# A change to a kernel

A Trainium2 kernel in raw Bass. Each change is traced through the code before it is run; then its result is given, and at the end why.

## The inputs

From the reference program:

~~~python
kernel_name = 'mk_adj_resnorm_d1_adj_512_05374a'
_drawn_inputs = setup_inputs
def setup_inputs(seed: int = 0):
    np.random.seed(seed)
    _w = jnp.asarray
    def _rec_inputs():
        import jax
        import jax.numpy as jnp
        _gk = jax.random.key(seed)
        x = -0.0002928 + 1 * jax.random.normal(jax.random.fold_in(_gk, 1), (8, 2048, 512), jnp.float32)
        _w = (1.0 + jnp.arange(2048, dtype=jnp.float32)) ** -0.5
        _w = _w / _w.mean()
        _pij = jnp.clip(0.0078125 * _w[:, None] * _w[None, :], 0.0, 1.0)
        _a = jax.random.uniform(jax.random.fold_in(_gk, 2), (8, 2048, 2048)) < _pij
        adj = _a.astype(jnp.int32)
        return x, adj
    x, adj = _rec_inputs()
    def _L0_gnn_setup():
        import jax, jax.numpy as jnp
        import numpy as np
        NEG_INF = -9000000000000000.0
        ALPHA = 0.2
        key = jax.random.key(seed)
        k1, k2, k3, k4, k5 = jax.random.split(key, 5)
        B, N, F_in, F_out, H = (4, 2048, 512, 64, 8)
        x = jax.random.normal(k1, (B, N, F_in), dtype=jnp.float32)
        adj = jax.random.randint(k2, (B, N, N), 0, 2, dtype=jnp.int32)
        W = jax.random.normal(k3, (H, F_in, F_out), dtype=jnp.float32) * (1.0 / np.sqrt(F_in))
        a1 = jax.random.normal(k4, (H, F_out), dtype=jnp.float32) * (1.0 / np.sqrt(2 * F_out))
        a2 = jax.random.normal(k5, (H, F_out), dtype=jnp.float32) * (1.0 / np.sqrt(2 * F_out))
        return {'x': x, 'adj': adj, 'W': W, 'a1': a1, 'a2': a2}
    _L0_gnn_all = _L0_gnn_setup()
    _L0_gnn_in = {k: v for k, v in _L0_gnn_all.items() if k in ('W', 'a1', 'a2', )}
    del _L0_gnn_all
    return {
        "x": x,
        "adj": adj,
        "L0_gnn_W": _L0_gnn_in["W"],
        "L0_gnn_a1": _L0_gnn_in["a1"],
        "L0_gnn_a2": _L0_gnn_in["a2"],
    }
def setup_inputs(seed=0):
    import zlib
    import numpy as np
    out = dict(_drawn_inputs(seed))
    spreads = {}
    factors = {}
    for name, (base, spread) in spreads.items():
        noise = np.random.default_rng([zlib.crc32(name.encode()), seed]).standard_normal(out[name].shape)
        drawn = base * np.exp(spread * noise) if base else spread * noise
        out[name] = jnp.asarray(drawn.astype(out[name].dtype))
    for name, factor in factors.items():
        out[name] = (out[name] * factor).astype(out[name].dtype)
    return out
~~~

## The kernel

This version passes the check below. Parts that the changes do not touch are left out, as marked.

~~~python
from contextlib import ExitStack
import concourse.bass as bass
from concourse import mybir
P = 128
ALU = mybir.AluOpType
ACT = mybir.ActivationFunctionType
AX = mybir.AxisListType
F32 = mybir.dt.float32
F16 = mybir.dt.float16
BF16 = mybir.dt.bfloat16
FP8 = mybir.dt.float8e4
FP8_WIDE = mybir.dt.float8e5
U32 = mybir.dt.uint32
I32 = mybir.dt.int32
RMAX = bass.bass_isa.ReduceOp.max
SLOPE = 0.2
EPS_LN = 1e-5
SPLIT_TOP = 2.0 ** 14
TINY = 2.0 ** -80
STEEP = 2.0 ** 100
STEP_UP = 2.0 ** 15
BLK = 512
QUADS = 2
DVE_SLOTS = {1: {0: (7,), 1: ()}, 2: {0: (7,), 1: (7,)}, 3: {0: (6, 7), 1: (7,)}}
CUTS_EARLY = {0: (0, 1)}
CUTS_LATE = {0: (2, 3, 4, 5, 6, 7)}
CUTS = ((0, 1), (2,), (3,), (4,), (5,), (6,), (7,), ())
def cuts_of(k, h):
    if k == 0:
        return CUTS_EARLY.get(h, ()), CUTS_LATE.get(h, ())
    return CUTS[h], ()
def gat_kernel(nc, x, adj, W, a1, a2, out):
    B, N, F = x.shape
    H, _, O = W.shape
    O1 = O + 1
    FC = F // P
    JC = N // P
    IT = BLK // P
    KB = N // BLK
    JQ = JC // QUADS
    JH = JC // 2
    assert F == H * O == 512 and KB % 2 == 0 and H == 2 * IT == 8 and JC == IT * KB and FC == 4
    PIECES = 2 * IT
    UNITS = KB * H
    NBLK = B * KB
    TILE_UNIT = [3 * i // 2 for i in range(JC)]
    LOAD_UNIT = [max(v - 1, 0) for v in TILE_UNIT]
    XSUM_UNIT, S_UNIT, STURN_UNIT, STAT_UNIT = 24, 25, 27, 28
    H_BANKS = (7, 6, 2)
    def dve_slots(unit):
        k, h = divmod((unit - 2) % UNITS, H)
        if unit in (0, 1) or k * H + h == STAT_UNIT:
            return DVE_SLOTS[1]
        if (k and h in (2, 3)) or k * H + h in (0, STAT_UNIT + 1):
            return DVE_SLOTS[2]
        return DVE_SLOTS[3]
    FIRST = 6
    LOW = 32
    PARTS = 3
    S1_ROWS = PARTS * KB * H
    x_tiles = x.rearrange("b (c p e) f -> (b c) e p f", p=P, e=2)
    adj_tiles = adj.rearrange("b (c p e) j -> (b c) e p j", p=P, e=2)
    x_blocks = x.rearrange("b (k c p e) f -> (b k) p c (e f)", k=KB, p=P, e=2)
    out_blocks = out.rearrange("b (k c p e) f -> (b k) p c (e f)", k=KB, p=P, e=2)
    s1_rows = nc.dram_tensor("s1_rows", [(NBLK + KB) * H, BLK], F32, kind="Internal").ap()
    with ExitStack() as ctx:
        def sb(name, shape, dt):
            return ctx.enter_context(nc.sbuf_tensor(name, shape, dt))
        start = {}
        def sem(name, free=None):
            s = ctx.enter_context(nc.semaphore(name))
            start[s] = 0 if free is None else free + 1
            return s
        def at(signal, count):
            return count + start[signal]
        ps = ctx.enter_context(nc.psum_tensor("ps", [P, 8, 512], F32))
        BANK_S1 = 4
        BANK_X = 6
        BANK_MEAN = 6
        BANK_SUM = 7
        BANK_PARTS = 7
        b_both = sb("b_both", [P, JC, H, 2, O1], F16)
        b_hi, b_lo = b_both[:, :, :, 0, :], b_both[:, :, :, 1, :]
        d_hi = sb("d_hi", [P, JC, H, O1], F16)
        d_lo = sb("d_lo", [P, JC, H, O1], F16)
        maskT = [sb(f"maskT{i}", [P, JC // 2, 2 * BLK], FP8) for i in range(2)]
        m_pos = [sb(f"m_pos{i}", [P, JC // 2, 2 * BLK], FP8) for i in range(2)]
# ... lines 88 to 108 left out
        r_row = sb("r_row", [P, JC, H], F32)
        e_b = sb("e_b", [P, JC, H], F32)
        e_d = sb("e_d", [P, JC, H], F32)
        k_b = sb("k_b", [P, JC, H], F32)
        k_d = sb("k_d", [P, JC, H], F32)
        xmax = sb("xmax", [P, JC], F32)
        stat = sb("stat", [P, H + 1], F32)
        stat_all = sb("stat_all", [P, H + 1], F32)
        w_norm = sb("w_norm", [P, 1], F32)
        bound = sb("bound", [P, 1], F32)
        bound_next = sb("bound_next", [P, 1], F32)
        bound_inv = sb("bound_inv", [P, 1], F32)
        kappa = sb("kappa", [P, 1], F32)
        kappa_mean = sb("kappa_mean", [P, 1], F32)
        prod = sb("prod", [P, 512], F32)
        prod_d = sb("prod_d", [P, 512], F32)
        x_sum = sb("x_sum", [P, F], F32)
        mean_f = sb("mean_f", [P, H, O1], F32)
        mean_part = sb("mean_part", [P, H, O1], F16)
        mean_next = sb("mean_next", [P, H, O1], F16)
        mean = sb("mean", [P, H, O1], F16)
        neg_part = sb("neg_part", [P, IT, O1], F32)
        total = [sb(f"total{i}", [P, IT, O1], F32) for i in range(2)]
        den_inv = [sb(f"den_inv{i}", [P, IT], F32) for i in range(2)]
        den_scaled = [sb(f"den_scaled{i}", [P, IT], F32) for i in range(2)]
        ln_stats = sb("ln_stats", [P, IT, 6], F32)
        ln_mv = sb("ln_mv", [P, IT, 2], F32)
        ln_var = sb("ln_var", [P, IT], F32)
        minus_half = sb("minus_half", [P, IT], F32)
        ln_rstd = sb("ln_rstd", [P, IT], F32)
        ident = sb("ident", [P, P], F32)
        ones = sb("ones", [P, P], F32)
        tiny_bf = sb("tiny_bf", [P, P], BF16)
        w_loaded = sem("w_loaded")
        a_loaded = sem("a_loaded")
        adj_loaded = [sem(f"adj_loaded{i}") for i in range(2)]
        x_loaded = [sem(f"x_loaded{i}") for i in range(2)]
        first_loaded = [sem(f"first_loaded{i}") for i in range(FIRST)]
        s1_stored = sem("s1_stored")
        s1_loaded = [sem(f"s1_loaded{i}") for i in range(2)]
        out_stored = sem("out_stored", free=16)
        consts_made = sem("consts_made")
# ... lines 151 to 174 left out
        exp_made = sem("exp_made")
# ... lines 176 to 189 left out
        r_row_made = sem("r_row_made")
# ... lines 191 to 198 left out
        neg_made = sem("neg_made", free=1)
        pos_read = sem("pos_read", free=0)
        neg_read = sem("neg_read", free=1)
        unit_done = sem("unit_done", free=1)
        pos_summed = sem("pos_summed", free=1)
        total_made = sem("total_made")
        den_inverted = sem("den_inverted")
        den_made = sem("den_made")
# ... lines 207 to 212 left out
        y_normed = sem("y_normed")
        waited = {e.engine: sem(f"waited_{n}") for n, e in (("sp", nc.sync), ("pe", nc.tensor), ("act", nc.scalar),
                                                            ("dve", nc.vector), ("pool", nc.gpsimd))}
        def words(ap):
            return ap.bitcast(U32)
        def pairs(ap):
            return ap.bitcast(BF16)
        S = 2 * O1
        def slot(bank, it):
            return ps[:, bank + it // 2, it % 2 * S:(it % 2 + 1) * S]
        def slots(bank):
            return ps[:, bank:bank + 2, 0:2 * S].rearrange("p k (t l c) -> p k t c l", t=2, l=2)
        def first_x(i):
            if i % FIRST < 2:
                return x_in[i % FIRST][:]
            return m_neg[0][:].rearrange("p c i -> p (c i)").bitcast(F32)[:, (i % FIRST - 2) * F:(i % FIRST - 1) * F]
        def chunk(tile, j, i0, n):
            return tile[:, j // 2, 2 * i0 + j % 2:2 * (i0 + n):2]
        block = ctx.enter_context(nc.Block())
        @block.sync
        def _(sp):
            def load_s1(u, slot):
                sp.wait_ge(step_dve, at(step_dve, u - 1))
                sp.dma_start(s1_bc[slot][:], s1_rows[bass.ds(u, 1), :].rearrange("a n -> (a n)").partition_broadcast(P)
                             ).then_inc(s1_loaded[slot], 16)
            def load_piece(q, slot, pair, odd):
                sp.wait_ge(adj_cut, at(adj_cut, q - 1))
                sp.dma_start(adj_in[slot][:],
                             adj_tiles[bass.ds(pair, 1), odd, :, slot * JH * P:(slot + 1) * JH * P].rearrange("a p j -> (a p) j")
                             ).then_inc(adj_loaded[slot], 16)
            def turn_piece(q, slot, buf, it):
                sp.wait_ge(adj_cut, at(adj_cut, q + 1))
                sp.sem_inc(waited[sp.engine], 1)
                sp.dma_start_transpose(pairs(maskT[buf][:, slot * JH // 2:(slot + 1) * JH // 2, 2 * it * P:2 * (it + 1) * P]),
                                       pairs(adj_cut8[slot][:])).then_inc(piece_turned[slot], 16)
            def load_x(xi, slot, pair):
                sp.wait_ge(x_turned, at(x_turned, xi - 1))
                sp.wait_ge(x_maxed, at(x_maxed, xi - 1))
                sp.dma_start(x_in[slot][:], x_tiles[bass.ds(pair, 1), slot].rearrange("a p f -> (a p) f")
                             ).then_inc(x_loaded[slot], 16)
            def store_s1(n):
                sp.wait_ge(sT_copied, n + 1)
                for k in range(KB):
                    sp.dma_start(s1_rows[bass.ds((n * KB + k) * H, H), :], sT[32 * k:32 * k + H, :]
                                 ).then_inc(s1_stored, 16)
            def store_block(g, par):
                sp.wait_ge(y_normed, g + 1)
                sp.dma_start(out_blocks[bass.ds((g + NBLK) % NBLK, 1)].rearrange("a p c f -> (a p) c f"),
                             y[par][:].rearrange("p (c e) f -> p c (e f)", e=2)).then_inc(out_stored, 16)
            sp.sem_inc(out_stored, start[out_stored])
            for slot in range(2):
                sp.sem_inc(piece_turned[slot], start[piece_turned[slot]])
            for i in range(JC):
                if i >= FIRST:
# ... lines 267 to 288 left out
            with nc.Fori(0, B, engines=[sp.engine], hint_back_edge=True) as b:
                for k in range(KB):
                    g = b * KB + k
                    for h in range(H):
                        unit = k * H + h
                        u = g * H + h
                        if unit == 2:
                            with sp.If(b > 0):
                                store_block(g - 1, 1)
                        if unit == UNITS - 2:
                            sp.wait_ge(s1_stored, 16 * KB * (b + 2))
                        load_s1(u + 2, h % 2)
                        for t in range(JC):
                            if LOAD_UNIT[t] == unit == 0:
                                load_x(JC * (b + 1) + t, t % 2, ((b + 1) * (JC // 2) + t // 2) % (NBLK * IT // 2))
                        for i in cuts_of(k, h)[0] + cuts_of(k, h)[1]:
                            sp.wait_ge(neg_made, at(neg_made, H * g))
                            sp.sem_inc(waited[sp.engine], 1)
                            turn_piece(PIECES * (g + 1) + i, i % 2, (k + 1) % 2, i // 2)
                            load_piece(PIECES * (g + 1) + i + 2, i % 2,
                                       ((g + 1) * (IT // 2) + (i + 2) // 4) % (NBLK * IT // 2), (i + 2) // 2 % 2)
                        for t in range(JC):
                            if LOAD_UNIT[t] == unit > 0:
                                load_x(JC * (b + 1) + t, t % 2, ((b + 1) * (JC // 2) + t // 2) % (NBLK * IT // 2))
                        if unit == STURN_UNIT + 1:
                            store_s1(b + 1)
                        if h == 5:
                            if k:
                                store_block(g - 1, (k - 1) % 2)
            store_block(NBLK - 1, 1)
            sp.wait_ge(out_stored, at(out_stored, 16 * NBLK))
            for slot in range(2):
                sp.wait_ge(adj_loaded[slot], 16 * ((NBLK + 1) * IT + 1))
                sp.wait_ge(piece_turned[slot], at(piece_turned[slot], 16 * (NBLK + 1) * IT))
                sp.wait_ge(x_loaded[slot], 16 * NBLK * IT // 2)
                sp.wait_ge(s1_loaded[slot], 16 * (B * UNITS // 2 + 1))
        @block.tensor
        def _(pe):
            def turn_x(xi, tile, loaded, nth, slot):
                pe.wait_ge(xT_copied, at(xT_copied, xi - 1))
                pe.wait_ge(loaded, 16 * (nth + 1))
                for fc in range(FC):
                    mm = pe.transpose(ps[:, BANK_X + slot, fc * P:(fc + 1) * P],
                                      tile[:, fc * P:(fc + 1) * P], ident[:])
                mm.then_inc(x_turned, 1)
            def turn_x_sum(n):
                if type(n) is int:
                    pe.wait_ge(x_added, at(x_added, JC))
                else:
                    pe.wait_ge(x_summed, 16 * JC * n)
                pe.wait_ge(xT_copied, at(xT_copied, JC * (n + 1)))
                for fc in range(FC):
                    mm = pe.matmul(ps[:, BANK_SUM, fc:fc + 1], x_sum[:, fc * P:(fc + 1) * P], ones[:, 0:1],
                                   start=True, stop=True)
                mm.then_inc(x_sum_turned, 1)
            def sum_scores(n):
                pe.wait_ge(xT_copied, at(xT_copied, JC * (n + 1)))
                for fc in range(FC):
                    for k in range(KB):
                        mm = pe.matmul(ps[32 * k:32 * (k + 1), BANK_X, :], wa[:, fc, :], xT[:, fc, k * BLK:(k + 1) * BLK],
                                       start=(fc == 0), stop=(fc == FC - 1))
                mm.then_inc(sT_summed, 1)
            def turn_s1(n):
                pe.wait_ge(s1_cut, 4 * (n + 1))
                for t in range(IT):
                    mm = pe.matmul(ps[0:S1_ROWS, BANK_PARTS, t * P:(t + 1) * P],
                                   s1_parts[:, t, :, :, :].rearrange("p a k h -> p (a k h)"), ident_bf[:], start=True, stop=True)
                mm.then_inc(s1_turned, 1)
            def spread_s1(unit):
                pe.matmul(ps[:, BANK_S1 + unit % 2, :], s1_pick[:, unit:unit + 1].to_broadcast([S1_ROWS, P]), s1_T[:],
                          start=True, stop=True).then_inc(s1_spread, 1)
            def turn_scores(n):
                pe.wait_ge(sT_copied, n + 1)
                pe.wait_ge(x_sum_spread, n + 1)
                for t in range(IT):
                    mm = pe.transpose(ps[:, BANK_X + 1, t * P:(t + 1) * P], sT[:, t * P:(t + 1) * P], ident[:])
                mm.then_inc(s_turned, 1)
            def mean_h(n):
                pe.wait_ge(x_sum_spread, n + 1)
                for fc in range(FC):
                    mm = pe.matmul(ps[:, BANK_MEAN, :], prod[:, fc * P:(fc + 1) * P], W_sb[:, fc, :],
                                   start=(fc == 0), stop=(fc == FC - 1))
                mm.then_inc(h_mean_summed, 1)
# ... lines 372 to 392 left out
            with nc.Fori(0, B, engines=[pe.engine], hint_back_edge=True) as b:
                for jc in range(JC):
# ... lines 395 to 398 left out
                    if jc == 2:
                        pe.wait_ge(neg_read, at(neg_read, b * UNITS - 1))
                    if jc >= 3:
                        pe.wait_ge(hi_d_made, b * JC + jc - 2)
# ... lines 403 to 406 left out
                for k in range(KB):
                    g = b * KB + k
                    for h in range(H):
# ... lines 410 to 412 left out
                        if unit == 0:
                            pe.wait_ge(mean_made, b + 1)
                            pe.wait_ge(lo_made, at(lo_made, 2 * JC * b + JC - 1))
                            pe.sem_inc(waited[pe.engine], 1)
                        pe.wait_ge(pos_read, at(pos_read, u))
                        pe.sem_inc(waited[pe.engine], 1)
                        for qd in range(QUADS):
                            pe.wait_ge(pos_made, at(pos_made, QUADS * u + qd + 1))
                            pe.sem_inc(waited[pe.engine], 1)
                            if unit == 0 and qd:
                                pe.wait_ge(lo_made, at(lo_made, 2 * JC * (b + 1) - 7))
                                pe.sem_inc(waited[pe.engine], 1)
                            for it in range(IT):
                                acc = slot(0, it)
                                for j in range(qd * JQ, (qd + 1) * JQ):
                                    if unit == 0 and it == 0 and j >= JC - 3:
                                        pe.wait_ge(lo_made, at(lo_made, 2 * JC * b + 2 * j + 1))
                                        pe.sem_inc(waited[pe.engine], 1)
                                    mask = chunk(m_pos[hp], j, it * P, P).bitcast(FP8_WIDE)
                                    mm = pe.matmul(acc, mask, b_both[:, j, h, :, :], start=(j == 0 and it % 2 == 0),
# ... lines 433 to 453 left out
                        pe.wait_ge(neg_made, at(neg_made, u + 1))
                        pe.sem_inc(waited[pe.engine], 1)
                        pe.wait_ge(neg_read, at(neg_read, u - 1))
                        pe.sem_inc(waited[pe.engine], 1)
                        for it in range(IT):
                            acc = ps[:, 2 + hp, it * O1:(it + 1) * O1]
# ... lines 460 to 465 left out
        def _(act):
            def cut_piece(q, slot, nth):
                act.wait_ge(adj_loaded[slot], 16 * (nth + 1))
                act.sem_inc(waited[act.engine], 1)
                act.wait_ge(piece_turned[slot], at(piece_turned[slot], 16 * nth))
                act.sem_inc(waited[act.engine], 1)
                nc.scalar.activation(adj_cut8[slot][:], adj_in[slot][:], ACT.Relu, scale=STEEP, saturate=False
                                     ).then_inc(adj_cut, 1)
            def copy_xT(xi, slot, col):
                act.wait_ge(x_turned, at(x_turned, xi + 1))
                bank = ps[:, BANK_X + slot, :].rearrange("p (c n) -> p c n", c=FC)
                nc.scalar.activation(xT[:, :, col:col + P], bank, ACT.Copy).then_inc(xT_copied, 1)
            def copy_s1(n):
                act.wait_ge(s1_turned, n + 1)
                nc.scalar.activation(s1_T[:], ps[0:S1_ROWS, BANK_PARTS, :], ACT.Copy).then_inc(s1_T_copied, 1)
            def copy_scores(n):
                act.wait_ge(sT_summed, n + 1)
                nc.scalar.activation(sT[:], ps[:, BANK_X, :], ACT.Copy).then_inc(sT_copied, 1)
            def exponentials(n):
                act.wait_ge(s_rel_made, n + 1)
                nc.scalar.activation(e_b[:], s2_rel[:], ACT.Exp)
                nc.scalar.activation(e_d[:], s2_rel[:], ACT.Exp, scale=SLOPE)
                nc.scalar.activation(r_next[:], r_in[:], ACT.Exp, scale=SLOPE - 1.0).then_inc(exp_made, 1)
            def compare(u, h, unit):
                act.wait_ge(s1_spread, u + 1)
                act.sem_inc(waited[act.engine], 1)
                act.wait_ge(neg_made, at(neg_made, u - 1))
                act.sem_inc(waited[act.engine], 1)
                act.wait_ge(pos_summed, at(pos_summed, u - 1))
                act.sem_inc(waited[act.engine], 1)
                for qd in range(QUADS):
                    for c in range(JQ):
# ... lines 498 to 518 left out
            with nc.Fori(0, B, engines=[act.engine], hint_back_edge=True) as b:
                for k in range(KB):
                    g = b * KB + k
                    for h in range(H):
# ... lines 523 to 530 left out
                        if unit == STURN_UNIT:
                            copy_scores(b + 1)
                        if unit == STAT_UNIT + 2:
                            copy_s1(b + 1)
                        if unit < UNITS - 1:
                            compare(u + 1, (h + 1) % H, unit + 1)
                        else:
                            exponentials(b + 1)
                            with act.If(b < B - 1):
                                act.wait_ge(s2_turned, b + 2)
                                act.sem_inc(waited[act.engine], 1)
                                compare(u + 1, 0, 0)
                        for i in late:
                            cut_piece(PIECES * (g + 1) + i, i % 2, (g + 1) * IT + i // 2)
        @block.vector
        def _(dve):
            V = nc.vector
            def max_x(tile, loaded, nth, col):
                dve.wait_ge(loaded, 16 * (nth + 1))
                V.tensor_reduce(xmax[:, col:col + 1], tile, AX.X, ALU.max,
                                apply_absolute_value=True).then_inc(x_maxed, 1)
            def take_pos(u, h):
                hp = h % 2
                dve.wait_ge(pos_summed, at(pos_summed, u + 1))
                dve.wait_ge(att_made, at(att_made, u - 1))
                dve.sem_inc(waited[dve.engine], 1)
                V.tensor_reduce(total[hp][:], slots(0), AX.X, ALU.add).then_inc(pos_read, 1)
            def take_neg(u, h, it0):
                hp = h % 2
                r = r_row[:, it0:it0 + IT, h:h + 1].to_broadcast([P, IT, O1])
                dve.wait_ge(unit_done, at(unit_done, u + 1))
                neg = ps[:, 2 + hp, 0:IT * O1].rearrange("p (t c) -> p t c", t=IT)
                V.tensor_tensor(neg_part[:], neg, r, ALU.mult).then_inc(neg_read, 1)
                dve.wait_ge(neg_read, at(neg_read, u + 1))
                V.tensor_tensor(total[hp][:], total[hp][:], neg_part[:], ALU.add).then_inc(total_made, 1)
                dve.wait_ge(total_made, u + 1)
                V.reciprocal(den_inv[hp][:], total[hp][:, :, O]).then_inc(den_inverted, 1)
            def ln_first_half(g, par):
                dve.wait_ge(y_made, 16 * (g + 1))
                for t in range(IT // 2):
                    V.bn_stats(ln_stats[:, t, :], y[par][:, t, :])
            def ln_statistics(g, par):
                for t in range(IT // 2, IT):
                    ins = V.bn_stats(ln_stats[:, t, :], y[par][:, t, :])
                ins.then_inc(ln_stats_made, 1)
                dve.wait_ge(ln_stats_made, g + 1)
                dve.sem_inc(waited[dve.engine], 1)
                for t in range(IT):
                    ins = V.bn_aggr(ln_mv[:, t, :], ln_stats[:, t, :])
                ins.then_inc(ln_mv_made, 1)
                dve.wait_ge(ln_mv_made, g + 1)
                V.tensor_scalar(ln_var[:], ln_mv[:, :, 1], EPS_LN, None, ALU.add).then_inc(ln_var_made, 1)
            def ln_apply(g, par):
                dve.wait_ge(ln_rstd_made, g + 1)
                for t in range(IT):
                    ins = V.tensor_scalar(y[par][:, t, :], y[par][:, t, :], ln_mv[:, t, 0:1], ln_rstd[:, t:t + 1],
                                          ALU.subtract, ALU.mult)
                ins.then_inc(y_normed, 1)
            def spread_x_sum(n):
                dve.wait_ge(x_sum_turned, n + 1)
                for fc in range(FC):
                    ins = V.tensor_scalar(prod[:, fc * P:(fc + 1) * P], ones[:], ps[:, BANK_SUM, fc:fc + 1], None,
                                          ALU.mult)
                ins.then_inc(x_sum_spread, 1)
            def score_maxima(n):
                dve.wait_ge(s_turned, n + 1)
                V.tensor_copy(s_col[:].rearrange("p (k t) s -> p t k s", t=IT),
                              ps[:, BANK_X + 1, :].rearrange("p (t k s) -> p t k s", t=IT, k=KB)[:, :, :, 0:2 * H]
                              ).then_inc(s_col_copied, 1)
                dve.wait_ge(s_col_copied, n + 1)
                dve.wait_ge(x_maxed, at(x_maxed, JC * (n + 1)))
                V.tensor_reduce(stat[:, 0:H], s_col[:, :, H:2 * H].rearrange("p j k -> p k j"), AX.X, ALU.max)
                V.tensor_reduce(stat[:, H:H + 1], xmax[:], AX.X, ALU.max).then_inc(stat_made, 1)
            def cut_s1(n):
                s1 = s_col[:].rearrange("p (k t) s -> p t k s", t=IT)[:, :, :, 0:H]
                V.tensor_copy(s1_parts[:, :, 0, :, :], s1).then_inc(s1_cut, 1)
                dve.wait_ge(s1_cut, 4 * n + 1)
                V.tensor_tensor(s1_rest[:], s1, s1_parts[:, :, 0, :, :], ALU.subtract).then_inc(s1_cut, 1)
                dve.wait_ge(s1_cut, 4 * n + 2)
                V.tensor_copy(s1_parts[:, :, 1, :, :], s1_rest[:]).then_inc(s1_cut, 1)
                dve.wait_ge(s1_cut, 4 * n + 3)
                V.tensor_tensor(s1_parts[:, :, 2, :, :], s1_rest[:], s1_parts[:, :, 1, :, :], ALU.subtract).then_inc(s1_cut, 1)
            def exponents(n):
                dve.wait_ge(stat_spread, n + 1)
                top = stat_all[:, 0:H].unsqueeze(1).to_broadcast([P, JC, H])
                V.tensor_tensor(s2_rel[:], s_col[:, :, H:2 * H], top, ALU.subtract)
                V.tensor_tensor(r_in[:], s_col[:, :, 0:H], top, ALU.add).then_inc(r_sum_made, 1)
                V.tensor_scalar(bound_next[:], stat_all[:, H:H + 1], w_norm[:, 0:1], 1e-20, ALU.mult, ALU.max
                                ).then_inc(bound_step, 1)
                dve.wait_ge(r_sum_made, n + 1)
                V.tensor_scalar(r_in[:], r_in[:], 0.0, None, ALU.max).then_inc(s_rel_made, 1)
                dve.wait_ge(bound_step, 3 * n + 1)
                V.reciprocal(bound_inv[:], bound_next[:]).then_inc(bound_step, 1)
                dve.wait_ge(bound_step, 3 * n + 2)
                V.tensor_scalar(kappa[:], bound_inv[:], SPLIT_TOP, None, ALU.mult)
                V.tensor_scalar(kappa_mean[:], bound_inv[:], SPLIT_TOP / N, None, ALU.mult
                                ).then_inc(bound_step, 1)
                dve.wait_ge(bound_step, 3 * n + 3)
            def no_edge(n):
                both = slice(0, 2 * LOW)
                dve.wait_ge(h_mean_summed, n + 1)
                V.tensor_scalar(mean_f[both, :, 0:O], ps[both, BANK_MEAN, :].rearrange("p (h o) -> p h o", h=H),
                                kappa_mean[both, 0:1], None, ALU.mult).then_inc(mean_step, 1)
                dve.wait_ge(mean_step, 2 * n + 1)
                V.tensor_copy(mean_part[both], mean_f[both]).then_inc(mean_step, 1)
                V.tensor_copy(mean_next[0:1], mean_f[0:1])
                dve.wait_ge(mean_step, 2 * n + 2)
                V.tensor_tensor(mean_next[LOW:LOW + 1], mean_f[LOW:LOW + 1], mean_part[LOW:LOW + 1], ALU.subtract
                                ).then_inc(mean_next_made, 1)
            def turn_s2(n):
                s2 = s_col[:, :, H:2 * H]
                V.tensor_scalar(s2_steep[:], s2, STEEP, None, ALU.mult)
                V.tensor_scalar(s2_neg[:], s2, -1.0, None, ALU.mult).then_inc(s2_turned, 1)
                dve.wait_ge(s2_turned, n + 1)
            def batch_start(b):
                dve.wait_ge(exp_made, b + 1)
                V.tensor_copy(r_row[:], r_next[:]).then_inc(r_row_made, 1)
                V.tensor_scalar(k_b[:], e_b[:], kappa[:, 0:1], None, ALU.mult)
                V.tensor_scalar(k_d[:], e_d[:], kappa[:, 0:1], None, ALU.mult).then_inc(k_made, 1)
                V.tensor_scalar(b_hi[:, :, :, O], e_b[:], SPLIT_TOP, None, ALU.mult)
                V.tensor_scalar(d_hi[:, :, :, O], e_d[:], SPLIT_TOP, None, ALU.mult).then_inc(den_hi_made, 1)
                dve.wait_ge(mean_next_made, b + 1)
                V.tensor_copy(mean[:], mean_next[:]).then_inc(mean_made, 1)
                dve.wait_ge(den_hi_made, b + 1)
                V.scalar_tensor_tensor(out=b_lo[:, :, :, O], in0=e_b[:], scalar=SPLIT_TOP, in1=b_hi[:, :, :, O],
                                       op0=ALU.mult, op1=ALU.subtract)
                V.scalar_tensor_tensor(out=d_lo[:, :, :, O], in0=e_d[:], scalar=SPLIT_TOP, in1=d_hi[:, :, :, O],
                                       op0=ALU.mult, op1=ALU.subtract)
                dve.wait_ge(r_row_made, b + 1)
                dve.wait_ge(k_made, b + 1)
            def split_chunk(b, jc):
                bank = ps[:, H_BANKS[jc % 3], :].rearrange("p (h o) -> p h o", h=H)
                full_b = prod[:].rearrange("p (h o) -> p h o", h=H)
                full_d = prod_d[:].rearrange("p (h o) -> p h o", h=H)
                kb = k_b[:, jc, :].unsqueeze(2).to_broadcast([P, H, O])
                kd = k_d[:, jc, :].unsqueeze(2).to_broadcast([P, H, O])
                dve.wait_ge(h_summed, b * JC + jc + 1)
                V.tensor_tensor(b_hi[:, jc, :, 0:O], bank, kb, ALU.mult)
                dve.wait_ge(lo_made, at(lo_made, 2 * JC * b + 2 * jc - 1))
                V.tensor_tensor(full_b, bank, kb, ALU.mult).then_inc(hi_b_made, 1)
                V.tensor_tensor(d_hi[:, jc, :, 0:O], bank, kd, ALU.mult)
                dve.wait_ge(lo_made, at(lo_made, 2 * JC * b + 2 * jc))
                V.tensor_tensor(full_d, bank, kd, ALU.mult).then_inc(hi_d_made, 1)
            def compare(u, h, nth, unit):
                hp = h % 2
                dve.wait_ge(neg_made, at(neg_made, u - 1))
                dve.sem_inc(waited[dve.engine], 1)
                dve.wait_ge(s1_loaded[hp], 16 * (nth + 1))
                dve.sem_inc(waited[dve.engine], 1)
                for qd, chunks in dve_slots(unit).items():
                    for c in chunks:
                        j = qd * JQ + c
                        ins = V.tensor_scalar(chunk(m_pos[hp], j, 0, BLK).bitcast(FP8_WIDE), s1_bc[hp][:], s2_neg[:, j, h:h + 1],
                                              STEP_UP, ALU.is_gt, ALU.mult, saturate=False)
                ins.then_inc(step_dve, 1)
            def make_pos(u, h, mask, qd, first_of_block=None):
                hp = h % 2
                if qd == 0:
                    if first_of_block is not None:
                        for slot in range(2):
                            dve.wait_ge(piece_turned[slot], at(piece_turned[slot], 16 * IT * (first_of_block + 1)))
                            dve.sem_inc(waited[dve.engine], 1)
                    dve.wait_ge(step_dve, at(step_dve, u + 1))
                dve.wait_ge(step_act, at(step_act, QUADS * u + qd + 1))
                js = slice(qd * JQ // 2, (qd + 1) * JQ // 2)
                V.tensor_tensor(words(m_pos[hp][:, js, :]), words(m_pos[hp][:, js, :]),
                                words(mask[:, js, :]), ALU.bitwise_and).then_inc(pos_made, 1)
            def make_neg(u, h, mask):
                hp = h % 2
                dve.wait_ge(unit_done, at(unit_done, u - 1))
                dve.wait_ge(pos_made, at(pos_made, QUADS * (u + 1)))
                V.tensor_tensor(words(m_neg[hp][:]), words(m_pos[hp][:]), words(mask[:]), ALU.bitwise_xor
                                ).then_inc(neg_made, 1)
            def make_masks(u, h, mask, first_of_block=None, before=None):
                for qd in range(QUADS):
                    make_pos(u, h, mask, qd, first_of_block)
                if before is not None:
                    take_pos(u - 1, before)
                make_neg(u, h, mask)
# ... lines 710 to 712 left out
            V.nop().then_inc(neg_made, start[neg_made])
            V.nop().then_inc(pos_read, start[pos_read])
            V.nop().then_inc(neg_read, start[neg_read])
            V.memset(tiny_bf[:], TINY).then_inc(tiny_bf_made, 1)
            dve.wait_ge(consts_made, 1)
# ... lines 718 to 721 left out
            dve.wait_ge(pick_step, 2)
            V.tensor_tensor(s1_pick[:], s1_pick[:], ident_bf[0:S1_ROWS, 2 * KB * H:3 * KB * H], ALU.add).then_inc(pick_step, 1)
            V.memset(wa[:], 0.0)
            V.memset(mean_f[:], SPLIT_TOP)
            V.memset(mean_next[:], 0.0).then_inc(setup_step, 1)
            for i in range(JC):
# ... lines 728 to 731 left out
                if 4 <= i < 8:
                    fc = i - 4
                    ins = V.scalar_tensor_tensor(out=y[0][:, fc, :], in0=W_sb[:, fc, :], scalar=-1.0, in1=W_sb[:, fc, :],
                                                 op0=ALU.mult, op1=ALU.max)
                    if fc == FC - 1:
                        ins.then_inc(w_abs_made, 1)
                if i >= 8:
                    n, fc = divmod(i - 8, FC)
                    done = 1 + 2 * (i - 8)
                    dve.wait_ge(setup_step, done)
                    V.tensor_tensor(prod[:], W_sb[:, fc, :], y[1][:, n, :], ALU.mult).then_inc(setup_step, 1)
                    dve.wait_ge(setup_step, done + 1)
                    V.tensor_reduce(wa[:, fc, n * H:(n + 1) * H], prod[:].rearrange("p (h o) -> p h o", h=H),
                                    AX.X, ALU.add).then_inc(setup_step, 1)
            dve.wait_ge(setup_step, 1 + 2 * 2 * FC)
            V.nop().then_inc(wa_made, 1)
# ... lines 748 to 756 left out
            with nc.Fori(0, B, engines=[dve.engine], hint_back_edge=True) as b:
                batch_start(b)
                for jc in range(JC):
# ... lines 760 to 764 left out
                    if jc == 6:
                        compare(b * UNITS + 1, 1, b * (UNITS // 2), 1)
                    if jc in (7, 8):
                        make_pos(b * UNITS + 1, 1, maskT[0], jc - 7)
                    if jc == 9:
                        make_neg(b * UNITS + 1, 1, maskT[0])
                    for when, work in ((11, ln_first_half), (12, ln_statistics), (14, ln_apply)):
                        if jc == when:
                            with dve.If(b > 0):
                                work(KB * b - 1, 1)
                for k in range(KB):
                    g = b * KB + k
                    for h in range(H):
                        unit = k * H + h
                        u = g * H + h
                        if unit == UNITS - 1:
                            with dve.If(b < B - 1):
                                make_masks(u + 1, 0, maskT[0], g + 1)
# ... lines 783 to 785 left out
                        elif unit > 0:
                            make_masks(u + 1, h + 1, maskT[k % 2], before=h)
                        else:
                            take_pos(u, h)
                        if unit in TILE_UNIT:
                            t = TILE_UNIT.index(unit)
                            max_x(x_in[t % 2][:], x_loaded[t % 2], b * (JC // 2) + t // 2, t)
                        if unit == XSUM_UNIT + 1:
                            spread_x_sum(b + 1)
                        if unit == STAT_UNIT:
                            score_maxima(b + 1)
                            cut_s1(b + 1)
                        if unit == STAT_UNIT + 1:
                            exponents(b + 1)
                        if unit == STAT_UNIT + 2:
                            no_edge(b + 1)
                            turn_s2(b + 1)
                            dve.sem_inc(waited[dve.engine], 1)
                        for when, work in ((1, ln_first_half), (2, ln_statistics), (3, ln_apply)):
                            if h == when and k:
                                work(g - 1, (k - 1) % 2)
                        if unit < UNITS - 2:
                            compare(u + 2, (h + 2) % H, g * (H // 2) + (h + 2) // 2, unit + 2)
                        elif unit == UNITS - 2:
                            with dve.If(b < B - 1):
                                compare(u + 2, 0, (g + 1) * (H // 2), 0)
                        take_neg(u, h, k * IT)
            ln_first_half(NBLK - 1, 1)
            ln_statistics(NBLK - 1, 1)
            ln_apply(NBLK - 1, 1)
        @block.gpsimd
        def _(pool):
            G = nc.gpsimd
            def add_first_x(i):
                pool.wait_ge(x_added, at(x_added, i))
                pool.wait_ge(first_loaded[i % FIRST], 16 * (i // FIRST + 1))
                G.tensor_tensor(x_sum[:], x_sum[:], first_x(i), ALU.add).then_inc(x_added, 1)
            def add_x(xi, t, odd, pair):
                if t > 0:
                    pool.wait_ge(x_summed, 16 * xi)
                    pool.sem_inc(waited[pool.engine], 1)
                G.dma_start(x_sum[:], x_tiles[bass.ds(pair, 1), odd].rearrange("a p f -> (a p) f"),
                            accum_op=ALU.add).then_inc(x_summed, 16)
            def clear_x_sum(n):
                pool.wait_ge(x_sum_turned, n + 1)
                pool.sem_inc(waited[pool.engine], 1)
                G.memset(x_sum[:], 0.0).then_inc(x_sum_cleared, 1)
                pool.wait_ge(x_sum_cleared, n + 1)
                pool.sem_inc(waited[pool.engine], 1)
            def spread_maxima(n):
                pool.wait_ge(stat_made, n + 1)
                pool.sem_inc(waited[pool.engine], 1)
                G.partition_all_reduce(stat_all[:], stat[:], P, RMAX).then_inc(stat_spread, 1)
            def deviation(g):
                pool.wait_ge(ln_var_made, g + 1)
                G.tensor_tensor(ln_rstd[:], ln_var[:], minus_half[:], ALU.pow).then_inc(ln_rstd_made, 1)
            def divide_unit(u, h, g, par):
                hp = h % 2
                pool.wait_ge(den_inverted, u + 1)
                G.tensor_tensor(den_scaled[hp][:], den_inv[hp][:], bound[:].to_broadcast([P, IT]), ALU.mult
                                ).then_inc(den_made, 1)
                if h == 0:
                    pool.wait_ge(out_stored, at(out_stored, 16 * (g - 1)))
                pool.wait_ge(den_made, u + 1)
                G.tensor_tensor(y[par][:, :, h * O:(h + 1) * O], total[hp][:, :, 0:O],
                                den_scaled[hp][:].unsqueeze(2).to_broadcast([P, IT, O]), ALU.mult).then_inc(att_made, 1)
            def residual(g, par):
                pool.wait_ge(att_made, at(att_made, UNITS // KB * (g + 1)))
                pool.sem_inc(waited[pool.engine], 1)
                G.dma_start(y[par][:].rearrange("p (c e) f -> p c (e f)", e=2),
                            x_blocks[bass.ds((g + NBLK) % NBLK, 1)].rearrange("a p c f -> (a p) c f"),
                            accum_op=ALU.add).then_inc(y_made, 16)
            G.memset(ones[:], 1.0)
            G.memset(minus_half[:], -0.5)
            G.memset(x_sum[:], 0.0)
            G.memset(ident[:], 0.0).then_inc(ident_step, 1)
            pool.wait_ge(ident_step, 1)
            G.affine_select(out=ident[:], in_=ident[:], compare_op=ALU.not_equal, fill=1.0, base=0,
                            pattern=[[-1, P]], channel_multiplier=1).then_inc(ident_made, 1)
            pool.wait_ge(ident_made, 1)
            G.nop().then_inc(consts_made, 1)
            G.nop().then_inc(x_added, start[x_added])
            G.nop().then_inc(att_made, start[att_made])
            G.nop().then_inc(lo_made, start[lo_made])
            for i in range(JC):
                add_first_x(i)
            clear_x_sum(0)
            spread_maxima(0)
            with nc.Fori(0, B, engines=[pool.engine], hint_back_edge=True) as b:
                pool.wait_ge(bound_step, 3 * b + 3)
                pool.wait_ge(att_made, at(att_made, UNITS * b))
                pool.sem_inc(waited[pool.engine], 1)
                G.tensor_copy(bound[:], bound_next[:]).then_inc(bound_taken, 1)
                with pool.If(b > 0):
                    residual(KB * b - 1, 1)
                for jc in range(JC):
                    full_b = prod[:].rearrange("p (h o) -> p h o", h=H)
                    full_d = prod_d[:].rearrange("p (h o) -> p h o", h=H)
                    pool.wait_ge(hi_b_made, b * JC + jc + 1)
                    G.tensor_tensor(b_lo[:, jc, :, 0:O], full_b, b_hi[:, jc, :, 0:O], ALU.subtract).then_inc(lo_made, 1)
                    pool.wait_ge(hi_d_made, b * JC + jc + 1)
                    G.tensor_tensor(d_lo[:, jc, :, 0:O], full_d, d_hi[:, jc, :, 0:O], ALU.subtract).then_inc(lo_made, 1)
                    if jc == 12:
                        with pool.If(b > 0):
                            deviation(KB * b - 1)
                pool.wait_ge(bound_taken, b + 1)
                for k in range(KB):
                    g = b * KB + k
                    for h in range(H):
                        unit = k * H + h
                        if unit in TILE_UNIT:
                            t = TILE_UNIT.index(unit)
                            add_x(JC * b + t, t, t % 2, ((b + 1) * (JC // 2) + t // 2) % (NBLK * IT // 2))
                        if unit == XSUM_UNIT + 1:
                            clear_x_sum(b + 1)
                        if h == 3 and k:
                            deviation(g - 1)
                        if h == 0 and k:
                            residual(g - 1, (k - 1) % 2)
                        if h:
                            divide_unit(g * H + h - 1, h - 1, g, k % 2)
                        if unit == STAT_UNIT:
                            spread_maxima(b + 1)
                        if h == H - 1:
                            divide_unit(g * H + h, h, g, k % 2)
            residual(NBLK - 1, 1)
            deviation(NBLK - 1)
_INS = ["x", "adj", "L0_gnn_W", "L0_gnn_a1", "L0_gnn_a2"]
def kernel(**inputs):
    import numpy as _np
    import concourse.bacc as _bacc
    from concourse import mybir as _mybir
    from concourse.bass_utils import run_bass_kernel_spmd as _run
    nc = _bacc.Bacc("TRN2", target_bir_lowering=False, num_devices=1, dynamic_dma_scratch_size=1024)
    arrays, args = {}, []
    for name in _INS:
        a = _np.ascontiguousarray(inputs[name])
        arrays[f"in_{name}"] = a
        args.append(nc.dram_tensor(f"in_{name}", a.shape, _mybir.dt.from_np(a.dtype), kind="ExternalInput").ap())
    shape = arrays["in_x"].shape
    args.append(nc.dram_tensor("out_0", shape, _mybir.dt.float32, kind="ExternalOutput").ap())
# ... lines 927 to 930 left out
~~~

## The check

Each version is built for the chip and then run in the instruction-level simulator with its race detector on. The run must end, and the outputs must be finite and agree with the reference within bounds. A version can fail by a data race, a semaphore race, a deadlock, NaN or inf, wrong values, a read of memory that it has not written, or a refusal by the build. The simulator fills memory that was never written with NaN and refuses most reads of bytes that still belong to an earlier tile. The race detector takes semaphore waits and drains, with what follows from them, as order. Queue order serves between TensorE's matmuls and transposes, except in the row-tile case below; on another engine it does not order a compute instruction's write after an earlier compute instruction's read, whatever the distance. It also counts as data races, when nothing orders them, two engines on one PSUM bank and 32-partition quadrant, reads included; two matmuls from different row tiles of one tiling mode into one bank and quadrant; and two Pool instructions in which different Q7 cores both read or both write the same 16 partitions, the cores being counted from each operand's start partition. A wait on an engine's compute instruction covers its earlier compute instructions. Most reads of SBUF or PSUM bytes last written under another tensor's name are refused, padding included.

## Change 1, to the kernel above

~~~diff
--- before.py
+++ after.py
@@ -21,7 +21,7 @@
 STEP_UP = 2.0 ** 15
 BLK = 512
 QUADS = 2
-DVE_SLOTS = {1: {0: (7,), 1: ()}, 2: {0: (7,), 1: (7,)}, 3: {0: (6, 7), 1: (7,)}}
+DVE_SLOTS = {1: {0: (7,), 1: (7,)}, 2: {0: (6, 7), 1: (7,)}, 3: {0: (6, 7), 1: (6, 7)}}
 CUTS_EARLY = {0: (0, 1)}
 CUTS_LATE = {0: (2, 3, 4, 5, 6, 7)}
 CUTS = ((0, 1), (2,), (3,), (4,), (5,), (6,), (7,), ())
@@ -51,7 +51,7 @@
         k, h = divmod((unit - 2) % UNITS, H)
         if unit in (0, 1) or k * H + h == STAT_UNIT:
             return DVE_SLOTS[1]
-        if (k and h in (2, 3)) or k * H + h in (0, STAT_UNIT + 1):
+        if (k and h in (3, 4)) or k * H + h in (0, STAT_UNIT + 1):
             return DVE_SLOTS[2]
         return DVE_SLOTS[3]
     FIRST = 6
@@ -127,9 +127,10 @@
         mean_part = sb("mean_part", [P, H, O1], F16)
         mean_next = sb("mean_next", [P, H, O1], F16)
         mean = sb("mean", [P, H, O1], F16)
-        neg_part = sb("neg_part", [P, IT, O1], F32)
+        neg_part = [sb(f"neg_part{i}", [P, IT, O1], F32) for i in range(2)]
         total = [sb(f"total{i}", [P, IT, O1], F32) for i in range(2)]
-        den_inv = [sb(f"den_inv{i}", [P, IT], F32) for i in range(2)]
+        den = [sb(f"den{i}", [P, IT], F32) for i in range(2)]
+        minus_one = sb("minus_one", [P, IT], F32)
         den_scaled = [sb(f"den_scaled{i}", [P, IT], F32) for i in range(2)]
         ln_stats = sb("ln_stats", [P, IT, 6], F32)
         ln_mv = sb("ln_mv", [P, IT, 2], F32)
@@ -312,7 +313,7 @@
                                 load_x(JC * (b + 1) + t, t % 2, ((b + 1) * (JC // 2) + t // 2) % (NBLK * IT // 2))
                         if unit == STURN_UNIT + 1:
                             store_s1(b + 1)
-                        if h == 5:
+                        if h == 6:
                             if k:
                                 store_block(g - 1, (k - 1) % 2)
             store_block(NBLK - 1, 1)
@@ -560,11 +561,7 @@
                 r = r_row[:, it0:it0 + IT, h:h + 1].to_broadcast([P, IT, O1])
                 dve.wait_ge(unit_done, at(unit_done, u + 1))
                 neg = ps[:, 2 + hp, 0:IT * O1].rearrange("p (t c) -> p t c", t=IT)
-                V.tensor_tensor(neg_part[:], neg, r, ALU.mult).then_inc(neg_read, 1)
-                dve.wait_ge(neg_read, at(neg_read, u + 1))
-                V.tensor_tensor(total[hp][:], total[hp][:], neg_part[:], ALU.add).then_inc(total_made, 1)
-                dve.wait_ge(total_made, u + 1)
-                V.reciprocal(den_inv[hp][:], total[hp][:, :, O]).then_inc(den_inverted, 1)
+                V.tensor_tensor(neg_part[hp][:], neg, r, ALU.mult).then_inc(neg_read, 1)
             def ln_first_half(g, par):
                 dve.wait_ge(y_made, 16 * (g + 1))
                 for t in range(IT // 2):
@@ -801,7 +798,7 @@
                             no_edge(b + 1)
                             turn_s2(b + 1)
                             dve.sem_inc(waited[dve.engine], 1)
-                        for when, work in ((1, ln_first_half), (2, ln_statistics), (3, ln_apply)):
+                        for when, work in ((2, ln_first_half), (3, ln_statistics), (4, ln_apply)):
                             if h == when and k:
                                 work(g - 1, (k - 1) % 2)
                         if unit < UNITS - 2:
@@ -841,8 +838,14 @@
                 G.tensor_tensor(ln_rstd[:], ln_var[:], minus_half[:], ALU.pow).then_inc(ln_rstd_made, 1)
             def divide_unit(u, h, g, par):
                 hp = h % 2
+                pool.wait_ge(pos_read, at(pos_read, u + 1))
+                pool.sem_inc(waited[pool.engine], 1)
+                pool.wait_ge(neg_read, at(neg_read, u + 1))
+                G.tensor_tensor(total[hp][:], total[hp][:], neg_part[hp][:], ALU.add).then_inc(total_made, 1)
+                pool.wait_ge(total_made, u + 1)
+                G.tensor_tensor(den[hp][:], total[hp][:, :, O], minus_one[:], ALU.pow).then_inc(den_inverted, 1)
                 pool.wait_ge(den_inverted, u + 1)
-                G.tensor_tensor(den_scaled[hp][:], den_inv[hp][:], bound[:].to_broadcast([P, IT]), ALU.mult
+                G.tensor_tensor(den_scaled[hp][:], den[hp][:], bound[:].to_broadcast([P, IT]), ALU.mult
                                 ).then_inc(den_made, 1)
                 if h == 0:
                     pool.wait_ge(out_stored, at(out_stored, 16 * (g - 1)))
@@ -857,6 +860,7 @@
                             accum_op=ALU.add).then_inc(y_made, 16)
             G.memset(ones[:], 1.0)
             G.memset(minus_half[:], -0.5)
+            G.memset(minus_one[:], -1.0)
             G.memset(x_sum[:], 0.0)
             G.memset(ident[:], 0.0).then_inc(ident_step, 1)
             pool.wait_ge(ident_step, 1)
@@ -898,7 +902,7 @@
                             add_x(JC * b + t, t, t % 2, ((b + 1) * (JC // 2) + t // 2) % (NBLK * IT // 2))
                         if unit == XSUM_UNIT + 1:
                             clear_x_sum(b + 1)
-                        if h == 3 and k:
+                        if h == 4 and k:
                             deviation(g - 1)
                         if h == 0 and k:
                             residual(g - 1, (k - 1) % 2)
~~~

### Trace

1. The hunks in order.
- a. `DVE_SLOTS`: VectorE takes more chunks of `m_pos`.
- b. `dve_slots`: table 2 is chosen at `h in (3, 4)`.
- c. `neg_part` becomes two buffers, `den_inv` becomes `den`, `minus_one` is new.
- d. SP `store_block` moves from h == 5 to h == 6 (`y_normed`, `out_stored`).
- e. `take_neg` keeps only the multiply into `neg_part[hp]`. The add, the reciprocal and the waits on `neg_read` and `total_made` leave VectorE.
- f. The LayerNorm stages move to h = 2, 3, 4.
- g. `divide_unit` gains waits on `pos_read` and `neg_read`, the add into `total[hp]`, and a `pow` into `den[hp]`.
- h. Pool gains a memset of `minus_one`.
- i. `deviation` moves to h == 4.

2. Slots (a, b). JQ = 16/2 = 8, so c = 6, 7 gives j in {6, 7, 14, 15}, all below 16. VectorE `compare` puts one `step_dve` increment on its last `ins`, so that count is unchanged. The chunk loop of ScalarE's `compare` is left out, so its use of `dve_slots` and its `step_act` counts cannot be traced.

3. `minus_one` and Pool operands (c, g, h). The memset precedes `G.memset(ident[:], 0.0).then_inc(ident_step, 1)`, and Pool then waits on `ident_step >= 1`. That wait covers the earlier memset, well before the first `divide_unit`. The operands `total`, `neg_part`, `den` and `minus_one` are SBUF fp32 tiles starting at partition 0, so there is no PSUM operand and each core keeps its own 16 partitions. `ALU.pow` has the same form as in `deviation`, and the strided `total[hp][:, :, O]` is fp32-aligned. The added space is 1040 + 16 bytes per partition.

4. Read after write in `divide_unit` (g). `pos_read` starts at 1, so `at(pos_read, u+1)` = u+2. `take_pos(0)` raises it to 2, which meets u = 0. `neg_read` starts at 2, so the wait is u+3, and `take_neg(0)` raises it to 3. For u = 255 the waits are 257 and 258, reached after 256 increments each. `total_made`, `den_inverted` and `den_made` each get one increment per unit, and each is awaited at u+1 before the next Pool read. Each semaphore has one incrementing engine, so no wait can be met by two sources.

5. Does `take_neg(u+2)` overwrite `neg_part[hp]` while Pool's add of unit u still reads it? In DVE iteration u+1, `make_masks(u+2, before=h)` calls `take_pos(u+1)`, and iteration u+2 calls `take_pos(u+2)` before `take_neg(u+2)`. `take_pos(u+2)` waits `at(att_made, u+1)`, meaning units 0..u are divided. That covers Pool's earlier add of unit u. At unit 31 the lines that call `take_pos` are partly left out. The same wait protects `total[hp]`.

6. Pool's own overwrites. `den[hp]` is written at u+2 and last read by the `den_scaled` multiply of u. Pool waited `den_made >= u+1` in between, which orders them. `den_scaled[hp]` is written at u+2 and read by the `att_made` multiply of u. The wait on `pos_read` at u+2 follows `take_pos(u+2)`, which itself followed `att_made` of u, so the order holds.

7. Removed waits (e). `dve.wait_ge(neg_read, at(neg_read, u + 1))` was VectorE's wait on its own multiply, which reads `r_row`. The next VectorE write of `r_row` is in `batch_start(b+1)`: `V.tensor_copy(r_row[:], r_next[:])`. In DVE order `take_neg(31, 7, 12)` is the last statement of the loop body. It reads `r_row[:, 12:16, 7:8]`. The back edge then leads to `batch_start(1)`, whose only wait before the copy is `dve.wait_ge(exp_made, 2)`.

8. Does `exp_made >= 2` follow from `take_neg(31)`? ScalarE runs `exponentials(1)` at unit 31, after `s_rel_made >= 2`, which DVE raises at unit 29. ScalarE's earlier `compare(31)` waits on `s1_spread >= 32`, on `neg_made` for count 30 and on `pos_summed` for count 30. `s1_spread >= 32` is needed before masks 31 can be made, so it precedes PE's unit 31 and hence `take_neg(31)`. None of these waits depends on `neg_read` reaching 34. The cuts for h = 7 are `CUTS[7] = ()`. ScalarE lines 523 to 530 are left out, but `take_neg(31)` needs `unit_done` of unit 31, which lies later than anything `exp_made` is shown to need. The `sem_inc(waited...)` calls wait on nothing. The Trainium skill does not say that a loop branch drains the engine. Its page "VectorE: DVE Perf Modes" describes the per-op flush as a start-to-start gap and not a visibility fence. The check gives queue order no weight for a write after a read on VectorE. So the copy into `r_row` is unordered against the read in `take_neg(31)`. This is a write-after-read race at the first batch boundary, b = 0 to 1, and B = 8 gives seven such boundaries.

9. What else did the removed waits cover? They also ordered all earlier DVE reads once per unit. `kappa`, `e_b` and `r_next` are read in `batch_start`. Later self-waits such as `step_dve` in `make_pos` and `s1_cut` in `cut_s1` come before their next writes. For `ln_mv`, `ln_apply(g-1)` at h = 4 is followed by `make_pos` waiting on a later `step_dve`, before the next `bn_aggr`. PE's reuse of banks 2 and 3 still waits on `neg_read`. Only `r_row` loses its order.

10. Shifted LayerNorm (d, f, i), k = 1, g = 1.
- Pool iteration 0 runs `residual(0)`.
- DVE iteration 2 waits on `y_made >= 16`, and iteration 3 raises `ln_var_made` to 1.
- Pool iteration 4 runs `deviation(0)` after `divide_unit(10)` of iteration 3. That divide needs `take_neg(10)`, made in DVE iteration 2.
- DVE iteration 4 runs `take_pos(12)`, which needs `att_made` for unit 10 only, and then `ln_apply` waits on `ln_rstd_made >= 1`. Pool supplies it before `divide_unit(11)`, so no cycle forms.
- SP at h = 6 waits on `y_normed >= 1`, raised at DVE h = 4. The s1 loads that DVE needs by then were issued at SP h ≤ 4.
- `divide_unit` at h = 0 of block g+1 waits on `out_stored` for block g-1, stored at SP h = 6 of block g. The counts are unchanged.

11. Batch start on Pool. `divide_unit(31)` needs `take_pos(31)` and `take_neg(31)`, both in DVE batch 0, while `split_chunk` waits on `lo_made` from Pool's batch 1. Pool finishes batch 0 without needing DVE's batch 1, so there is no deadlock.

12. Weighing. Counts, operands and cross-engine orders close. `pow` with -1 on a positive denominator replaces the reciprocal, and nothing printed points to a value fault. The fault found is the `r_row` overwrite in `batch_start(1)` after the read in `take_neg(31)`, which the removed `neg_read` self-wait used to order. It is present on every schedule. The forecast is a data race at the first batch boundary.

Verdict before the run: it fails with a data race (chance of passing: 15 in 100).

### Result

The version failed with a data race.

~~~text
RaceCondition: Single-core race (core 0)
WRITE(r_row) without proper synchronization with prior op READ(r_row) which is DVE instruction #499, but this WRITE is only synchronized with DVE instructions through #496.
Prior Instruction I-11515 : DVE TensorTensor wait:S[unit_done]>=R[DVE_tmp_11421] out=[dt.float32@neg_part1_set:[[260, 128], [1, 260]]] in=[dt.float32@ps_set+1536:[[4096, 128], [1, 260]], dt.float32@r_row_set+103:[[128, 128], [8, 4], [0, 65]]] op=AluOpType.mult  update:S[neg_read]++1
[cut]
~~~

## Trying a fix

Step 8 found this fault. WRITE(r_row) is `batch_start`'s copy; READ(r_row), DVE #499, is `take_neg`'s multiply into `neg_part1`, while the write is ordered only through #496. A `neg_read` wait before that copy supplies the missing order once per batch.

~~~diff
--- before.py
+++ after.py
@@ -642,4 +642,5 @@
             def batch_start(b):
                 dve.wait_ge(exp_made, b + 1)
+                dve.wait_ge(neg_read, at(neg_read, UNITS * b))
                 V.tensor_copy(r_row[:], r_next[:]).then_inc(r_row_made, 1)
                 V.tensor_scalar(k_b[:], e_b[:], kappa[:, 0:1], None, ALU.mult)
~~~

`neg_read` starts at 2, so batch b waits for 32b + 2: met by the opening nop at b = 0, and by `take_neg(31)` at b = 1. All counted increments precede the wait on VectorE, so no deadlock arises, and no space is added. Elsewhere `make_neg`'s `pos_made` wait appears to cover the lost order. The remaining risk is a second fault hidden behind the first, likely in left-out lines or in the shifted LayerNorm. Chance of passing: 82 in 100.

The patched version passed the check.

The pass confirms that the added wait orders the `r_row` copy after `take_neg(31)`, and no second fault showed in the simulator; the patched version was not run on a chip. The patch cures the fault. It gives up VectorE's freedom to start that copy before the last multiply completes, once per batch, and takes back no part of the change. The forecast's `make_neg` argument was not tested alone.

## Why change 1 failed

The deciding rule is the check's: outside TensorE, queue order does not order a compute instruction's write after an earlier compute instruction's read. Before the change, VectorE's own wait on `neg_read`, right after the multiply, gave that order at the end of every unit.

Harm on a chip is unsettled. The Trainium skill page "VectorE: DVE Perf Modes" measures stale same-engine reads after writes, which is a different hazard from this write after a read.

The trace in hindsight. Steps 7 and 8 decided it and hold: they traced the removed `neg_read` self-wait to the read of `r_row` in unit 31 and showed that `exp_made` does not follow that read.

Steps 2, 5 and 8 rested partly on left-out lines: ScalarE's chunk loop, the `take_pos` call at unit 31, and ScalarE's lines before `exponentials`. The message settles step 8: no hidden wait orders the copy after that multiply, and the loop branch gives no order either. The patched version adds one wait and nothing else. Its pass supports steps 2 and 5, "Only `r_row` loses its order" in step 9, and the `pow` accuracy assumed in step 12, in the simulator alone. The added wait also covers every VectorE instruction before that multiply, so the pass cannot show by itself that no other buffer lost its order at the batch boundary.

To carry over. When a change removes a self-wait on an engine other than TensorE, list every buffer read by the awaited instruction, or by an earlier one that the wait covered, and find that engine's next write of each, across the loop's back edge too. That write needs an order after the read: a wait that follows from the increment of the read or of a later compute instruction on that engine, or a drain.
